# A change to a kernel

A Trainium2 kernel in raw Bass. Each change is traced through the code before it is run; then its result is given, and at the end why.

## The inputs

The reference program's inputs, by name, type and shape:

~~~text
x: float32 [8, 512, 256]
cond_256: float32 [8, 64]
cond_64: float32 [8, 64]
mask_SxS_bk1: bool [512, 512]
L0_cond_Wq: float32 [256, 256]
L0_cond_Wk: float32 [256, 256]
L0_cond_Wv: float32 [256, 256]
L0_cond_Wo: float32 [256, 256]
L0_cond_rms_scale: float32 [256]
L0_cond_Wc: float32 [512, 64]
L0_cond_bc: float32 [512]
L1_cond_rms_w: float32 [256]
L1_cond_wg_W: float32 [256, 8]
L1_cond_wg_b: float32 [8]
L1_cond_gg_W: float32 [64, 8]
L1_cond_gg_b: float32 [8]
L1_cond_W1: float32 [8, 256, 512]
L1_cond_b1: float32 [8, 512]
L1_cond_W2: float32 [8, 512, 512]
L1_cond_b2: float32 [8, 512]
L1_cond_W3: float32 [8, 512, 256]
L1_cond_b3: float32 [8, 256]
L2_cond_input_basis: float32 [64, 256]
L2_cond_mode_to_rank: float32 [64, 64]
L2_cond_output_basis: float32 [64, 256]
L3_cond_q_right: float32 [4, 64]
L3_cond_spectral_gate: float32 [1, 1, 1, 64]
~~~

## The kernel

This version passes the check below. Parts that the changes do not touch are left out, as marked.

~~~python
import numpy as np
from contextlib import ExitStack
import concourse.bass as bass
import concourse.mybir as mybir
F32 = mybir.dt.float32
F32R = mybir.dt.float32r
BF16 = mybir.dt.bfloat16
U8 = mybir.dt.uint8
I32 = mybir.dt.int32
U32 = mybir.dt.uint32
ALU = mybir.AluOpType
ACT = mybir.ActivationFunctionType
AX = mybir.AxisListType
P = 128
B, S, E = 8, 512, 256
H = 16
D = E // H
C = 64
NX = 8
M = 512
KT = E // P
ST = S // P
NT = B * ST
GH = 4
NG = H // GH
GROUPS = B * NG
PARTS = 3
FIRST_SENDS = ((0, 2, 4), (1, 3), (5,)), ((1,), (), (4,))
FIRST_KEY_SENDS = ((0, 0),), ((5, 0), (2, 1), (3, 1))
PAIRS = [(0, 0), (1, 0), (0, 1), (1, 1), (0, 2), (2, 0)]
KQ = len(PAIRS) * D
STACK_STEPS = 3
MASKED = -7.0 * 2.0 ** 125
SHIFTS = 2
FLOOR = -1.0e38
TW = 256
TT = TW // P
TOPK = 2
NTILES = B * S * TOPK // TW + NX - 1
REGION = B * S + TW
NULL_ROW = NX * REGION
LOST_ROW = NULL_ROW + TW
RW = E + 2
KB = 64
BETA = 3
HT = M // P
CW = 512
NS, NL = 5, 4
QD = E // 4
W_COLS = ((0, KT * M), (KT * M, (KT + HT) * M), ((KT + HT) * M, (KT + HT) * M + HT * E))
W_ALL = W_COLS[2][1]
B_ALL = 2 * HT + E
CHUNKS = NX * W_ALL // CW
CHUNK_BUFFERS = 3
WARM = 12
MATRIX_PAUSE = 4
KNOWN = B - 2
EARLY = (KNOWN * S * TOPK - NX * (TW - 1)) // TW
LATE = NTILES - EARLY
assert EARLY % 2 == 0
HALVES = EARLY // 2, (LATE + 1) // 2
TABLE_PARTS = 5
class Signal:
    def __init__(self, sem, events, step=1):
        self.sem, self.value, n = sem, {}, 0
        for event in events:
            n += step
            self.value[event] = n
    def at(self, event):
        return self.sem, self.value[event]
class Count:
    def __init__(self, sem, stages):
        self.sem, self.value, self.n, total = sem, {}, 0, 0
        for stage, steps in stages:
            total += steps
            self.value[stage] = total
    def at(self, stage, before=0):
        return self.sem, self.value[stage] - before
class Queue:
    def __init__(self, engine):
        self.engine, self.seen = engine, {}
    def wait_ge(self, sem, value):
        if value > self.seen.get(sem.name, 0):
            self.seen[sem.name] = value
            self.engine.wait_ge(sem, value)
# ... lines 86 to 88 left out
    for st in range(ST):
# ... lines 90 to 94 left out
    for st in range(ST):
# ... lines 96 to 104 left out
    for st in range(ST):
# ... lines 106 to 148 left out
        for st in range(ST):
# ... lines 150 to 194 left out
def attention_order(out):
    def project_steps(b):
        return [("project", b, qk, half) for qk in range(2) for half in range(2)]
    def value_steps(b):
        steps = [("project_v", b, st) for st in range(ST)]
        for n in reversed(range(STACK_STEPS if b else 0)):
            steps.insert(n + 1, ("stack", b, n))
        return steps
    def finish_steps(b):
        return [("project_o", b, st) for st in range(ST)] + [("chain", b)]
    chains, todo, rests, parted = [], [], [], []
    def work_off():
        step = todo.pop(0)
        if step[0] == "chain":
            chains.append(chain(step[1], out))
        else:
            out.append(step)
            if step[0] == "project":
                rests.append(("rest",) + step[1:])
        if todo and todo[0][0] == "stack":
            work_off()
    for half in range(2):
        for qk in range(2):
# ... lines 218 to 224 left out
        out.append(("send_key", half, 1))
        for qk, part in ((0, 0), (0, 1), (1, 0), (0, 2), (1, 2)):
            out.append(("send", qk, half, part))
    out.extend((("masks", 1), ("constants",)))
    for i in range(GROUPS + 3):
        b = i // NG
        if i % NG == 0 and b + 1 < B:
# ... lines 232 to 236 left out
        for k in range(ST):
            if i % NG == 2 and k == 2 and 0 <= b - 1 < B - 1:
                todo += finish_steps(b - 1)
            g, kt = (i - 2, k - 2) if k > 1 else (i - 3, ST - 2 + k)
            for n in range(GH):
                if i < GROUPS:
                    out.append(("row", i, n, k))
                if k == 0 and n == 0 and 0 <= i - 1 < GROUPS:
                    out.append(("split_maxima", i - 1))
# ... lines 246 to 297 left out
    def fetch(layer, j):
        if j < NTILES:
            out.append(("fetch_weights", layer, j))
    def fetch_rows(j):
        if j < NTILES:
            out.extend((("fetch_rows", j), ("fetch_biases", j)))
    def add_output(j, tt):
        if j >= 0:
            out.append(("add", j, tt))
    def small_step(matrix):
        if next(later, out) is out and matrix:
            next(side, out)
# ... lines 310 to 353 left out
        for st in range(ST):
# ... lines 355 to 358 left out
def stages(order, name):
    return [tuple(at) for step, *at in order if step == name]
def build(nc, d, out):
    with ExitStack() as ctx:
        _build(nc, ctx, d, out)
def _build(nc, ctx, d, out):
    V, A, G, T = nc.vector, nc.scalar, nc.gpsimd, nc.tensor
# ... lines 366 to 369 left out
        def __init__(self):
            self.order = first
        def append(self, step):
            self.order.append(step)
        def extend(self, steps):
            self.order.extend(steps)
    writer = Writer()
    def piece_by_piece():
        for _ in range(MATRIX_PAUSE):
            yield
        for _ in pieces:
            writer.extend(side)
            side.clear()
            yield
        writer.extend(side)
        side.clear()
    def later(chains):
        for rest in chains:
            yield from rest
        for st in range(ST):
            writer.append(("project_o", B - 1, st))
            yield
        yield from chain(B - 1, writer)
# ... lines 393 to 398 left out
    def sb(name, shape, dt=F32):
        return phase.enter_context(nc.sbuf_tensor(name, shape, dt))
    def lasting(name, shape, dt=F32):
        return ctx.enter_context(nc.sbuf_tensor(name, shape, dt))
    bank = [ctx.enter_context(nc.psum_tensor(f"bank{i}", [P, 512], F32)) for i in range(8)]
# ... lines 404 to 412 left out
    with nc.sbuf_tensor("stacks0", [P, 2, H, S], BF16) as stacks0:
        pass
    w0 = lasting("w0", [P, W_ALL // CW, 2, CW], F32R)
    with ExitStack() as before:
        x2T = [before.enter_context(nc.sbuf_tensor(f"x2T{i}", [P, KT, S], F32)) for i in range(2)]
        fin = [before.enter_context(nc.sbuf_tensor(f"fin{i}", [P, ST, E], F32)) for i in range(2)]
        x2b = [before.enter_context(nc.sbuf_tensor(f"x2b{i}", [P, ST, E], F32)) for i in range(NL)]
    upper = lasting("upper", [P, P], BF16)
    ones = lasting("ones", [P, P], BF16)
    xw = lasting("xw", [P, ST, RW])
    rows2 = lasting("rows2", [P, TT, RW])
    biases1 = lasting("biases1", [P, B_ALL])
    x1T = lasting("x1T", [P, KT, S])
    xin = [lasting(f"xin{i}", [P, ST, E]) for i in range(2)]
    osb = lasting("osb", [P, ST, E])
    oT_last = lasting("oT_last", [P, NG // 2, S])
    wo = lasting("wo", [P, NG // 2, E])
    squared = [lasting(f"squared{i}", [P, E], BF16) for i in range(2)]
    gain_shift = [lasting(f"gain_shift{i}", [P, 2 * E]) for i in range(2)]
    gain, shift = ([a[:, n * E:(n + 1) * E] for a in gain_shift] for n in range(2))
    wg = lasting("wg", [P, KT, NX])
# ... lines 434 to 450 left out
    tj = lasting("tj", [P, 2, LATE, NX])
    tv = lasting("tv", [P, 5, LATE])
    loaded = lasting("loaded", [P, NTILES + 2])
    wqk = sb("wqk", [P, 2, KT, E])
    wv = sb("wv", [P, KT, E])
    xT = [sb(f"xT{i}", [P, KT, S]) for i in range(2)]
    parts = [sb(f"parts{i}", [P, 2, PARTS, S], BF16) for i in range(2)]
    rest = [sb(f"rest{i}", [P, S]) for i in range(2)]
    identb = sb("identb", [P, P], BF16)
    mneg = sb("mneg", [P, 2, ST, S], BF16)
    qst = [stacks0[:, 0], sb("qst1", [P, H, S], BF16)]
    kst = [stacks0[:, 1], sb("kst1", [P, H, S], BF16)]
    vaug = [sb(f"vaug{i}", [P, ST, H, D + 1]) for i in range(2)]
    junk = [sb(f"junk{i}", [P, S], BF16) for i in range(2)]
    rowmax = [sb(f"rowmax{i}", [P, GH, ST]) for i in range(2)]
    m2 = [sb(f"m2_{i}", [P, ST, P], BF16) for i in range(2)]
    mrow = [sb(f"mrow{i}", [GH * SHIFTS, S], BF16) for i in range(2)]
    pt = [sb(f"pt{i}", [P, S]) for i in range(12)]
    turned = [sb(f"turned{i}", [P, 16, 32]) for i in range(2)]
    rden = [sb(f"rden{i}", [P, 16]) for i in range(2)]
    oT = [sb("oT0", [P, NG // 2, S]), oT_last]
    mask8 = osb[:, :, :].rearrange("p s e -> p (s e)").bitcast(U8).rearrange("p (a s t) -> p a s t", a=2, s=ST)
    condS = sb("condS", [C + 1, B])
    condw = sb("condw", [C, 3, B])
    before_rows = [a[:, :, :].rearrange("p s c -> p (s c)") for a in (xw, rows2)]
    wc, rmsb, modulations = before_rows[0][0:C + 1, 0:2 * E], before_rows[0][0:B, 2 * E:3 * E], before_rows[1][0:B, 0:2 * E]
    w_parts = [sb(f"w_parts{i}", [P, 2, CW], F32R) for i in range(CHUNK_BUFFERS)]
    phase.close()
    def tile_buffers(i):
        return ([sb(f"rowsT{i}_{n}", [P, KT, TW], F32R) for n in range(2)], [sb(f"hid1_{i}_{n}", [P, HT, TW], F32R) for n in range(2)],
                [sb(f"hid2_{i}_{n}", [P, HT, TW], F32R) for n in range(2)])
    biases, rows = [sb("biases0", [P, B_ALL])], [sb(f"rows{i}", [P, TT, RW]) for i in range(2)]
    full = [sb(f"full{i}", [P, TW]) for i in range(4)]
    first_tile_buffers = tile_buffers(0)
    w = [w0, sb("w1", [P, W_ALL // CW, 2, CW], F32R)]
    rowsT, hid1, hid2 = zip(first_tile_buffers, tile_buffers(1))
    yout = [sb(f"yout{i}", [P, TT, E]) for i in range(2)]
    biases += [biases1] + [sb(f"biases{i}", [P, B_ALL]) for i in range(2, NS)]
    rows += [rows2] + [sb(f"rows{i}", [P, TT, RW]) for i in range(3, NS)]
    quat = sb("quat", [P, KT, E])
    obm = sb("obm", [P, E])
    basis = sb("basis", [P, 2, E])
    ab = [sb(f"ab{i}", [P, KT, E]) for i in range(B)]
    rcob = [sb(f"rcob{i}", [P, 2, E]) for i in range(2)]
    ctx.enter_context(phase)
    scratch = [a[:, :, :].rearrange("p k e -> p (k e)") for a in ab]
    w_flat = [a[:, :, :, :].rearrange("p c n x -> p (c n x)") for a in w]
    x2T_hi, x2T_lo = ([a[:, n * KT * S:(n + 1) * KT * S].rearrange("p (k s) -> p k s", k=KT) for a in w_flat] for n in range(2))
    ab_hi, ab_lo = ([a[:, 2 * KT * S + n * KT * E:2 * KT * S + (n + 1) * KT * E] for a in w_flat] for n in range(2))
    x_dram, xT_dram = d["x"], d["xT"]
    split_dram = nc.dram_tensor("split_parts", (B, 2, PARTS, H // 8 * P, S), BF16, kind="Internal").ap()
    modulation_dram = nc.dram_tensor("modulations", (B, 2 * E), F32, kind="Internal").ap()
    x2_dram = nc.dram_tensor("x2", (B * S + TW, E), F32, kind="Internal").ap()
    split_weights = nc.dram_tensor("split_weights", (NX, P, W_ALL // CW, 2, CW), U32, kind="Internal").ap()
    routed = nc.dram_tensor("routed", (LOST_ROW + P, RW), F32, kind="Internal").ap()
    def sem(name):
        return ctx.enter_context(nc.semaphore(name))
    def signal(name, events, step=1):
        return Signal(sem(name), events, step)
    def of(name):
        return stages(order, name)
# ... lines 512 to 514 left out
    v_projected = signal("v_projected", of("project_v"))
# ... lines 516 to 529 left out
    high = signal("high", projects)
# ... lines 531 to 542 left out
    rows_high = signal("rows_high", of("turn"))
    rectified = signal("rectified", [(n, *at) for s, *at in order for n in (1, 2) if s == f"layer{n}"])
    y_scaled = signal("y_scaled", of("layer3"))
    x2T_whole = signal("x2T_whole", of("turn_x2"))
    x2T_high = signal("x2T_high", of("turn_x2"))
    ab_high = signal("ab_high", [(b,) for b in range(B)])
    rests = signal("rests", of("rest"))
    gains = signal("gains", of("modulation"))
    max_found = signal("max_found", rows_at)
    cleared = signal("cleared", of("clear"))
    normal = Count(sem("normal"), [(at, 3 + at[0] % 2) for at in of("normalise")])
    squares = Signal(sem("squares"), [s for s in order if s[0] in ("square_o", "square_x1")])
    scaled = signal("scaled", of("scale"))
    PICKS = {"gate_max": 1, "gate_norm": 2, "pick": 2, "picked": 2, "index": 1}
# ... lines 557 to 559 left out
    TABLE = 4, 7, 3, 4, 6
    tables = Count(sem("tables"), [(s, TABLE[s[2]] + ((0, 0, 0, 0, 5), (1, 1, 0, 0, 0))[s[1]][s[2]]) for s in order if s[0] == "table"])
    MATRIX = {"gram": 2, "eliminate": 3, "norm": 3, "unit": 1,
              "gate_quat": 1, "right": 4, "left": 2, "spread": 4, "basis_copy": 1, "basis_quat": 5, "basis_done": 1,
              "ranked": 1, "combined": 1}
    ROOT = (1,) + (4,) * BETA
    ORTHOGONAL = (2,) + ROOT[1:] + (3, 3)
    def matrix_steps(s):
        if s[0] in ("orthogonalise", "root"):
            return ORTHOGONAL[s[1]] if s[0] == "orthogonalise" else ROOT[s[2]]
        return MATRIX[s[0]] - (s[0] == "left" and s[2] == 0)
# ... lines 571 to 579 left out
    constants_made = sem("constants_made")
    lows = signal("lows", projects)
    max_split = Count(sem("max_split"), [(at, SHIFTS) for at in of("split_maxima")])
    CHOICE = {"logits": 2, "gate_max": 1, "gate_norm": 1, "pick": 3, "picked": 2, "count": 1, "ranks": 7, "slot": 1, "index": 3,
              "weight": 1}
    gate_pool = Count(sem("gate_pool"), [(s, CHOICE[s[0]] - 2 * (s[0] in ("pick", "picked") and s[2] > 0) + 2 * (s == ("ranks", B - 1))) for s in order if s[0] in CHOICE and s[0::2] != ("weight", 0)])
    w_high = signal("w_high", of("split_chunk"))
    w_low = signal("w_low", of("split_chunk"))
    ROOTED = {"shift_rows": ST, "residual": 2 + 4 * BETA, "normalised": ST, "root_x1": 2 + 4 * BETA}
    rooted = Count(sem("rooted"), [(s, ROOTED[s[0]]) for s in order if s[0] in ROOTED])
    dma_w = [sem(f"dma_weights{i}") for i in range(2)]
    dma_wv, dma_masks = sem("dma_value_weights"), [sem(f"dma_masks{i}") for i in range(2)]
    dma_cond, dma_wo, dma_small, dma_pad = sem("dma_cond"), sem("dma_wo"), sem("dma_small"), sem("dma_pad")
    dma_x = [sem(f"dma_x{i}") for i in range(2)]
    dma_xin = [sem(f"dma_xin{i}") for i in range(2)]
    dma_parts = [sem(f"dma_parts{i}") for i in range(2)]
    dma_stack = [sem(f"dma_stack{i}") for i in range(2)]
# ... lines 597 to 612 left out
    CONSTANTS = 23
    MASKS = 4
    CHANGED = 2 * NTILES
    N_ENDS = NX
    N_SMALL, N_COND, N_WO, N_QUAT = 9, 4, 2 * GH, 7
    PREPARED = 1 + KT + 3
# ... lines 619 to 628 left out
    def evicted(step):
        name, *at = step
        at = tuple(at)
        if name in ("gram", "eliminate", "combined"):
            return matrix.at(step, 1 if name == "gram" else 0)
        return {"project": rests, "project_v": v_ready, "modulation": gains, "maxima_rows": max_rows, "project_o": o_ready,
                "turn_x1": x1T_ready, "gate": logits_ready, "place": ranks_ready, "mixed": mixed_ready, "turn": rows_split,
                "turn_x2": x2T_whole, "last": summed}[name].at(at)
    def misc_bank(step):
        n = misc_place[step]
        return bank[6 + n % 2], n >= 2 and evicted(misc_users[n - 2])
    def hidden_bank(step):
        n = hidden_place[step]
        if n < 4:
            return bank[n], False
        name, *at = hidden_users[n - 4]
        freed = summed.at(tuple(at)) if name == "last" else rectified.at((int(name[-1]), *at))
        return bank[n % 4], freed
    LAST_GROUP = GROUPS - 1
    def chunk_stored(c):
        return dma_split[c % CHUNK_BUFFERS], 16 * (c // CHUNK_BUFFERS + 1)
    def layer_loaded(layer, j):
        return dma_layer[layer][j % 2], 16 * (j // 2 + 1 + (j % 2 == 0))
    def biases_loaded(j):
        return dma_biases[j % NS], 16 * (j // NS + 1)
    def weights_of(j, layer, a, b):
        chunk, first = divmod(W_COLS[layer][0] + a, CW)
        return [w[j % 2][:, chunk, n, first:first + b - a] for n in range(2)]
    def last_product(layer, j):
        return multiplied[layer].at((j, (HT, HT, TT)[layer] - 1))
    def stacks_loaded(queue, b, half):
        if b == 0:
            queue.wait_ge(dma_first[half], 2 * 16 * len(PAIRS))
        else:
            for qk in range(2):
                queue.wait_ge(dma_stack[qk], 16 * len(PAIRS) * b)
    def first_rows(qk, half, part, r):
        assert PAIRS[r][qk] == part
        return ((qst, kst)[qk][0][r:KQ:len(PAIRS), half * (H // 2):(half + 1) * (H // 2), :], parts[qk][:, half, part, :])
    def last_col(b):
        return col_scored.at((b * NG + NG - 1, ST - 1, GH - 1))
    def weighed_all(gi):
        return weighed.at((gi, ST - 1))
# ... lines 672 to 674 left out
    def wide(a):
        return a.unsqueeze(2).to_broadcast([P, ST, NX])
    oh, eq = (gt[:, 4], gt[:, 5]), gt[:, 3]
    def serial(queue, count):
        def step(op, *args, **kw):
            if count.n:
                queue.wait_ge(count.sem, count.n)
            op(*args, **kw).then_inc(count.sem, 1)
            count.n += 1
        return step
    def first_guess(step, O, y, v):
        step(O.tensor_scalar, y.bitcast(I32), v.bitcast(I32), -0.5, float(0x5f3759df), ALU.mult, ALU.add)
    def better_guess(step, O, y, v, tmp):
        step(O.tensor_tensor, tmp, y, y, ALU.mult)
        step(O.tensor_tensor, tmp, tmp, v, ALU.mult)
        step(O.tensor_scalar, tmp, tmp, -0.5, 1.5, ALU.mult, ALU.add)
        step(O.tensor_tensor, y, y, tmp, ALU.mult)
    def inverse_rms(step, O, sums):
        step(O.tensor_scalar, sums[:, 1], sums[:, 0], 1.0 / E, 1e-6, ALU.mult, ALU.add)
        first_guess(step, O, sums[:, 3], sums[:, 1])
        for _ in range(BETA):
            better_guess(step, O, sums[:, 3], sums[:, 1], sums[:, 2])
    def projections_over(queue):
        queue.wait_ge(*v_projected.at((B - 1, ST - 1)))
        queue.wait_ge(*lows.at(projects[-1]))
        for qk in range(2):
            queue.wait_ge(dma_parts[qk], 32 * (B - 1))
    def stacks_over(queue):
        queue.wait_ge(*last_col(B - 1))
        queue.wait_ge(*max_found.at((LAST_GROUP, GH - 1, ST - 1)))
        queue.wait_ge(*max_turned.at((LAST_GROUP,)))
        queue.wait_ge(*cleared.at((LAST_GROUP, 2, 0)))
    def attention_over(queue):
        queue.wait_ge(*max_found.at((LAST_GROUP, GH - 1, ST - 1)))
        queue.wait_ge(*weighed_all(LAST_GROUP))
        queue.wait_ge(*normal.at((LAST_GROUP,)))
        for c in range(CHUNKS - CHUNK_BUFFERS, CHUNKS):
            queue.wait_ge(*chunk_stored(c))
    def sync_program(engine):
        sp = Queue(engine)
        start = nc.sync.dma_start
        def load_x(b):
            if b >= 2:
                sp.wait_ge(*v_projected.at((b - 2, ST - 1)))
            start(xT[b % 2][:, :, :], xT_dram[:, b * S:(b + 1) * S].rearrange("(k p) s -> p k s", p=P)).then_inc(dma_x[b % 2], 16)
        def load_gain(b):
            if b >= 2:
                sp.wait_ge(*rooted.at(("normalised", b - 2)))
            sp.wait_ge(dma_modulations, 16)
            start(gain_shift[b % 2][:, :], modulation_dram[b:b + 1].to_broadcast([P, 2 * E])).then_inc(dma_gain[b % 2], 16)
        def load_xin(b):
            if b >= 2:
                sp.wait_ge(*rooted.at(("normalised", b - 2)))
            start(xin[b % 2][:, :, :], x_dram[b * S:(b + 1) * S, :].rearrange("(j p) e -> p j e", p=P)).then_inc(dma_xin[b % 2], 16)
        start(wqk[:, 0], d["WqT"].rearrange("(k p) e -> p k e", p=P)).then_inc(dma_w[0], 16)
        load_x(0)
        start(wqk[:, 1], d["WkT"].rearrange("(k p) e -> p k e", p=P)).then_inc(dma_w[1], 16)
        start(mask8[:, 0], d["mask"].rearrange("(j p) t -> p j t", p=P)).then_inc(dma_masks[0], 16)
        load_x(1)
        start(wv[:, :, :], d["WvT"].rearrange("(k p) e -> p k e", p=P)).then_inc(dma_wv, 16)
        start(mask8[:, 1], d["maskT"].rearrange("(j p) t -> p j t", p=P)).then_inc(dma_masks[1], 16)
        for step in order:
            name, *at = step
            if name == "send":
                qk, half, part = at
                sp.wait_ge(*(high, middle, lows)[part].at((0, qk, half)))
                for r in FIRST_SENDS[qk][part]:
                    start(*first_rows(qk, half, part, r)).then_inc(dma_first[half], 16)
            elif name == "part" and at[0]:
                b, qk, half = at
                sp.wait_ge(*lows.at((b, qk, half)))
                start(split_dram[b, qk][:, half * P:(half + 1) * P, :].rearrange("n p s -> p n s"),
                      parts[qk][:, half]).then_inc(dma_parts[qk], 16)
# ... lines 748 to 753 left out
                    for r in range(n, len(PAIRS), STACK_STEPS):
                        start((qst, kst)[qk][b % 2][r:KQ:len(PAIRS), :, :].rearrange("d (a h) s -> d a (h s)", a=2),
                              split_dram[b, qk, PAIRS[r][qk]].rearrange("(a d h) s -> d a (h s)", a=2, d=D)).then_inc(dma_stack[qk], 16)
            elif name == "project_v":
                b, st = at
                if st == ST - 1 and b + 2 < B:
                    load_x(b + 2)
            elif name == "constants":
                start(condw[:, 0], d["condT"]).then_inc(dma_cond, 16)
                start(wc[0:C], d["WcT"]).then_inc(dma_cond, 16)
                start(wc[C:C + 1], d["bc"].unsqueeze(0)).then_inc(dma_cond, 16)
                start(rmsb, d["rms_scale"].unsqueeze(0).to_broadcast([B, E])).then_inc(dma_cond, 16)
                for g in range(GH):
                    for u in range(2):
                        start(wo[32 * g + D * u:32 * g + D * u + D],
                              d["WoT"].rearrange("(G u g d) e -> g u d G e", u=2, g=GH, d=D)[g, u]).then_inc(dma_wo, 16)
                load_xin(0)
                for dst, src in ((wg[:, :, :], d["wg_W"].rearrange("(k p) x -> p k x", p=P)),
# ... lines 772 to 888 left out
    def tensor_program(engine):
        pe = Queue(engine)
        def take(bank_and_signal):
            ps, freed = bank_and_signal
            if freed:
                pe.wait_ge(*freed)
            return ps
        def products(ps, weights, factors):
            for k, (w, x) in enumerate(zip(weights, factors)):
                for n, (p, q) in enumerate(((0, 0), (0, 1), (1, 0))):
                    product = T.matmul(ps, w[p], x[q], start=(k == 0 and n == 0), stop=(k == len(weights) - 1 and n == 2))
            return product
        def side_stage(step):
# ... lines 902 to 919 left out
            elif name == "combined":
# ... lines 921 to 925 left out
                for k in range(KT):
                    product = T.matmul(ps[:, k * E:(k + 1) * E], basis[:, b % 2, k * P:(k + 1) * P], rcob[b // 2 % 2][:, 1],
                                       start=True, stop=True)
                product.then_inc(side_pe.sem, 1)
        pe.wait_ge(ident_made, 2)
        for _ in range(WARM):
            T.matmul(bank[0][:, 0:P], ident[:, :], ident[:, :], start=True, stop=True)
        for step in order:
            name, *at = step
            if name == "project":
                b, qk, half = at
                ps = take(misc_bank(step))
                pe.wait_ge(dma_w[qk], 16)
                pe.wait_ge(dma_x[b % 2], 16 * (b // 2 + 1))
                for k in range(KT):
                    product = T.matmul(ps[:, :], wqk[:, qk, k, half * P:(half + 1) * P], xT[b % 2][:, k, :],
                                       start=(k == 0), stop=(k == KT - 1))
                product.then_inc(projected.sem, 1)
            elif name == "project_v":
                b, st = at
                ps = take(misc_bank(step))
                pe.wait_ge(dma_wv, 16)
                for k in range(KT):
                    product = T.matmul(ps[:, 0:E], xT[b % 2][:, k, st * P:(st + 1) * P], wv[:, k, :],
                                       start=(k == 0), stop=(k == KT - 1))
                product.then_inc(v_projected.sem, 1)
            elif name == "modulation":
                ps = take(misc_bank(step))
# ... lines 954 to 1083 left out
            elif name == "turn_x2":
# ... lines 1085 to 1087 left out
                for st in range(ST):
                    product = T.transpose(ps[:, st * P:(st + 1) * P], x2b[b % NL][:, st, k * P:(k + 1) * P], ident[:, :])
                product.then_inc(x2_turned.sem, 1)
            elif name == "last":
                b, st = at
# ... lines 1093 to 1100 left out
    def scalar_program(engine):
        act = Queue(engine)
        def square(sums, src, n):
            if n >= 2:
                act.wait_ge(squares.sem, n - 1)
            A.activation(squared[n % 2][:, :], src, ACT.Square, accum_out=sums).then_inc(squares.sem, 1)
        for step in order:
            name, *at = step
            if name == "project":
# ... lines 1110 to 1115 left out
                elif b:
                    act.wait_ge(dma_parts[qk], 32 * (b - 1))
                A.activation(parts[qk][:, half, 0, :], ps[:, :], ACT.Copy).then_inc(high.sem, 1)
            elif name == "send_key":
                half, n = at
                for r, part in FIRST_KEY_SENDS[n]:
                    act.wait_ge(*(high, middle)[part].at((0, 1, half)))
                    nc.scalar.dma_start(*first_rows(1, half, part, r)).then_inc(dma_first[half], 16)
            elif name == "part":
                b, qk, half = at
                n = project_place[b, qk, half]
                act.wait_ge(*rests.at((b, qk, half)))
                A.activation(parts[qk][:, half, 1, :], rest[n % 2][:, :], ACT.Copy).then_inc(middle.sem, 1)
            elif name == "project_v":
                b, st = at
                ps, _ = misc_bank(step)
                act.wait_ge(*v_projected.at((b, st)))
                if b >= 2:
                    act.wait_ge(*weighed_all((b - 2) * NG + NG - 1))
# ... lines 1135 to 1139 left out
            elif name == "modulation":
                ps, _ = misc_bank(step)
                act.wait_ge(*modulated.at(()))
                A.activation(modulations[:, E:2 * E], ps[0:B, 0:E], ACT.Copy).then_inc(shifts.sem, 1)
            elif name == "maxima_rows":
                gi, = at
                ps, _ = misc_bank(step)
                act.wait_ge(*max_turned.at((gi,)))
                if gi >= 2:
                    act.wait_ge(dma_mrow[gi % 2], 16 * (gi // 2))
                A.activation(mrow[gi % 2][:, :], ps[0:GH * SHIFTS, :], ACT.Copy).then_inc(max_rows.sem, 1)
            elif name == "col":
                gi, kt, hh = at
                n = col_place[gi, kt, hh]
                act.wait_ge(*col_scored.at((gi, kt, hh)))
                if n >= len(pt):
                    act.wait_ge(*weighed.at(cols_at[n - len(pt)][:2]))
                A.activation(pt[n % len(pt)][:, :], bank[3 + n % 2][:, :], ACT.Exp, scale=float(D) ** -0.5).then_inc(exped.sem, 1)
            elif name == "project_o":
                b, st = at
# ... lines 1160 to 1163 left out
                else:
                    act.wait_ge(masks_made, MASKS)
                A.activation(osb[:, st, :], ps[:, 0:E], ACT.Copy).then_inc(o_ready.sem, 1)
            elif name == "square_o":
                b, st = at
# ... lines 1169 to 1176 left out
            elif name == "turn_x1":
                b, k = at
                ps, _ = misc_bank(step)
                act.wait_ge(*x1_turned.at((b, k)))
                if b:
                    act.wait_ge(*gated.at((b - 1,)))
                A.activation(x1T[:, k, :], ps[:, :], ACT.Copy).then_inc(x1T_ready.sem, 1)
            elif name == "logits":
                b, = at
                ps, _ = misc_bank(("gate", b))
# ... lines 1187 to 1189 left out
                A.activation(logits[:, :, :].rearrange("p s x -> p (s x)"), ps[:, 0:(ST + 1) * NX],
                             ACT.Copy).then_inc(logits_ready.sem, 1)
            elif name == "gate_exp":
                b, = at
# ... lines 1194 to 1257 left out
    def vector_program(engine):
# ... lines 1259 to 1262 left out
        def gate_step(op, *args, **kw):
            op(*args, **kw).then_inc(gate_dve.sem, 1)
            gate_n[0] += 1
        def side_stage(step):
# ... lines 1267 to 1323 left out
            elif name == "right":
                i, = at
                R = (((0, 1), (1, 1), (2, 1), (3, 1)), ((1, -1), (0, 1), (3, -1), (2, 1)),
# ... lines 1327 to 1330 left out
            elif name == "left":
                i, k = at
                L = (((0, 1), (1, -1), (2, -1), (3, -1)), ((1, 1), (0, 1), (3, -1), (2, 1)),
# ... lines 1334 to 1366 left out
        def over_tiles(a, n):
            return a.unsqueeze(1).to_broadcast([P, n, NX])
        def over_experts(a, n):
            return a.unsqueeze(2).to_broadcast([P, n, NX])
        for step in order:
            name, *at = step
            if name == "rest":
                b, qk, half = at
                n = project_place[b, qk, half]
                ps, _ = misc_bank(("project", *at))
                dve.wait_ge(*projected.at((b, qk, half)))
                dve.wait_ge(*high.at((b, qk, half)))
                if n >= 2:
                    dve.wait_ge(*lows.at(projects[n - 2]))
                V.tensor_tensor(rest[n % 2][:, :], ps[:, :], parts[qk][:, half, 0, :], ALU.subtract).then_inc(rests.sem, 1)
            elif step == ("masks", 0):
                dve.wait_ge(dma_masks[0], 16)
# ... lines 1384 to 1589 left out
    def gpsimd_program(engine):
# ... lines 1591 to 1595 left out
        def constant(op, *args, **kw):
            if made[0]:
                pool.wait_ge(constants_made, made[0])
            op(*args, **kw).then_inc(constants_made, 1)
            made[0] += 1
        G.memset(ident[:, :], 0.0).then_inc(ident_made, 1)
        pool.wait_ge(ident_made, 1)
        G.affine_select(out=ident[:, :], in_=ident[:, :], compare_op=ALU.not_equal, fill=1.0, base=0, pattern=[[-1, P]],
                        channel_multiplier=1).then_inc(ident_made, 1)
# ... lines 1605 to 1608 left out
        for step in order:
            name, *at = step
            if name == "part":
# ... lines 1612 to 1614 left out
                G.tensor_tensor(parts[qk][:, half, 2, :], rest[n % 2][:, :], parts[qk][:, half, 1, :],
                                ALU.subtract).then_inc(lows.sem, 1)
            elif name == "constants":
                pool.wait_ge(*lows.at((0, 1, 1)))
                constant(G.memset, kst[1][KQ:KQ + SHIFTS, :, :], -1.0)
                for i in range(2):
                    constant(G.memset, m2[i][:, :, :], 0.0)
                constant(G.memset, elim[:, :], 0.0)
# ... lines 1623 to 1638 left out
                constant(G.affine_select, out=below[:, :], in_=below[:, :], compare_op=ALU.is_gt, fill=0.0, base=0,
                         pattern=[[-1, KB]], channel_multiplier=1)
                assert made[0] == CONSTANTS, made
            elif name == "split_chunk":
                c, = at
                n = c % CHUNK_BUFFERS
                pool.wait_ge(dma_chunk[n], 16 * (c // CHUNK_BUFFERS + 1))
                G.tensor_copy(w_parts[n][:, 0], w_parts[n][:, 1].bitcast(F32)).then_inc(w_high.sem, 1)
                pool.wait_ge(*w_high.at((c,)))
                G.tensor_tensor(w_parts[n][:, 1], w_parts[n][:, 1].bitcast(F32), w_parts[n][:, 0].bitcast(F32),
                                ALU.subtract).then_inc(w_low.sem, 1)
            elif name == "shift_rows":
                b, = at
# ... lines 1652 to 1764 left out
def kernel(**inputs):
# ... lines 1766 to 1771 left out
    def columns(b):
        return b.reshape(NX, M // P, P).transpose(0, 2, 1)
    def pairs(c):
        return c.reshape(B // 2, 2 * C).T
    def by_halves(m):
        return m.reshape(E, 2, H // 2, D).transpose(0, 1, 3, 2).reshape(E, E)
    def rows_of(m):
        return m.reshape(NX, m.shape[1] // P, P, m.shape[2]).transpose(0, 2, 1, 3).reshape(NX, P, -1)
# ... lines 1780 to 1794 left out
    d = {n[3:]: nc.dram_tensor(n, v.shape, mybir.dt.from_np(v.dtype), kind="ExternalInput").ap()
         for n, v in arrays.items()}
    out = nc.dram_tensor("out", (B * S, E), F32, kind="ExternalOutput").ap()
# ... lines 1798 to 1801 left out
~~~

## The check

Each version is built for the chip and then run in the instruction-level simulator with its race detector on. The run must end, and the outputs must be finite and agree with the reference within bounds. A version can fail by a data race, a semaphore race, a deadlock, NaN or inf, wrong values, a read of memory that it has not written, or a refusal by the build. The simulator fills memory that was never written with NaN and refuses most reads of bytes that still belong to an earlier tile.

## Change 1, to the kernel above

~~~diff
--- before.py
+++ after.py
@@ -225,7 +225,9 @@
         out.append(("send_key", half, 1))
         for qk, part in ((0, 0), (0, 1), (1, 0), (0, 2), (1, 2)):
             out.append(("send", qk, half, part))
-    out.extend((("masks", 1), ("constants",)))
+    out.extend((("masks", 1), ("load_x", 1)))
+    out.extend(("split_weights", n) for n in range(3))
+    out.append(("constants",))
     for i in range(GROUPS + 3):
         b = i // NG
         if i % NG == 0 and b + 1 < B:
@@ -239,6 +241,12 @@
                 todo += finish_steps(b - 1)
             g, kt = (i - 2, k - 2) if k > 1 else (i - 3, ST - 2 + k)
             for n in range(GH):
+                if n == 0 and i % NG == 3 and k == 0 and b + 2 < B:
+                    out.append(("load_x", b + 2))
+                if n == 3 and i == k == 0:
+                    out.extend(("split_x", 1, half) for half in range(KT))
+                if n == 1 and i % NG == 3 and k >= ST - KT and b + 2 < B:
+                    out.append(("split_x", b + 2, k - ST + KT))
                 if i < GROUPS:
                     out.append(("row", i, n, k))
                 if k == 0 and n == 0 and 0 <= i - 1 < GROUPS:
@@ -420,14 +428,12 @@
     upper = lasting("upper", [P, P], BF16)
     ones = lasting("ones", [P, P], BF16)
     xw = lasting("xw", [P, ST, RW])
-    rows2 = lasting("rows2", [P, TT, RW])
-    biases1 = lasting("biases1", [P, B_ALL])
     x1T = lasting("x1T", [P, KT, S])
     xin = [lasting(f"xin{i}", [P, ST, E]) for i in range(2)]
     osb = lasting("osb", [P, ST, E])
     oT_last = lasting("oT_last", [P, NG // 2, S])
     wo = lasting("wo", [P, NG // 2, E])
-    squared = [lasting(f"squared{i}", [P, E], BF16) for i in range(2)]
+    squared = lasting("squared", [P, E], BF16)
     gain_shift = [lasting(f"gain_shift{i}", [P, 2 * E]) for i in range(2)]
     gain, shift = ([a[:, n * E:(n + 1) * E] for a in gain_shift] for n in range(2))
     wg = lasting("wg", [P, KT, NX])
@@ -451,11 +457,11 @@
     tj = lasting("tj", [P, 2, LATE, NX])
     tv = lasting("tv", [P, 5, LATE])
     loaded = lasting("loaded", [P, NTILES + 2])
-    wqk = sb("wqk", [P, 2, KT, E])
-    wv = sb("wv", [P, KT, E])
-    xT = [sb(f"xT{i}", [P, KT, S]) for i in range(2)]
+    wqk, wv = ([sb(f"{name}{n}", shape, F32R) for n in range(2)] for name, shape in (("wqk", [P, 2, KT, E]), ("wv", [P, KT, E])))
+    xT = [sb(f"xT{n}", [P, KT, S], F32R) for n in range(2)]
     parts = [sb(f"parts{i}", [P, 2, PARTS, S], BF16) for i in range(2)]
-    rest = [sb(f"rest{i}", [P, S]) for i in range(2)]
+    rests_of = sb("rest", [P, 2, S])
+    rest = [rests_of[:, n] for n in range(2)]
     identb = sb("identb", [P, P], BF16)
     mneg = sb("mneg", [P, 2, ST, S], BF16)
     qst = [stacks0[:, 0], sb("qst1", [P, H, S], BF16)]
@@ -464,35 +470,40 @@
     junk = [sb(f"junk{i}", [P, S], BF16) for i in range(2)]
     rowmax = [sb(f"rowmax{i}", [P, GH, ST]) for i in range(2)]
     m2 = [sb(f"m2_{i}", [P, ST, P], BF16) for i in range(2)]
-    mrow = [sb(f"mrow{i}", [GH * SHIFTS, S], BF16) for i in range(2)]
-    pt = [sb(f"pt{i}", [P, S]) for i in range(12)]
+    mrows = sb("mrows", [2 * 32, S], BF16)
+    mrow = [mrows[32 * i:32 * i + GH * SHIFTS] for i in range(2)]
+    pts = sb("pt", [P, 12, S])
+    pt = [pts[:, n] for n in range(12)]
     turned = [sb(f"turned{i}", [P, 16, 32]) for i in range(2)]
     rden = [sb(f"rden{i}", [P, 16]) for i in range(2)]
     oT = [sb("oT0", [P, NG // 2, S]), oT_last]
     mask8 = osb[:, :, :].rearrange("p s e -> p (s e)").bitcast(U8).rearrange("p (a s t) -> p a s t", a=2, s=ST)
     condS = sb("condS", [C + 1, B])
     condw = sb("condw", [C, 3, B])
-    before_rows = [a[:, :, :].rearrange("p s c -> p (s c)") for a in (xw, rows2)]
+    before_rows = [a[:, :, :].rearrange("p s c -> p (s c)") for a in (xw, x1T)]
     wc, rmsb, modulations = before_rows[0][0:C + 1, 0:2 * E], before_rows[0][0:B, 2 * E:3 * E], before_rows[1][0:B, 0:2 * E]
     w_parts = [sb(f"w_parts{i}", [P, 2, CW], F32R) for i in range(CHUNK_BUFFERS)]
     phase.close()
     def tile_buffers(i):
         return ([sb(f"rowsT{i}_{n}", [P, KT, TW], F32R) for n in range(2)], [sb(f"hid1_{i}_{n}", [P, HT, TW], F32R) for n in range(2)],
                 [sb(f"hid2_{i}_{n}", [P, HT, TW], F32R) for n in range(2)])
-    biases, rows = [sb("biases0", [P, B_ALL])], [sb(f"rows{i}", [P, TT, RW]) for i in range(2)]
+    biases, rows = [sb(f"biases{i}", [P, B_ALL]) for i in range(2)], [sb(f"rows{i}", [P, TT, RW]) for i in range(3)]
     full = [sb(f"full{i}", [P, TW]) for i in range(4)]
     first_tile_buffers = tile_buffers(0)
     w = [w0, sb("w1", [P, W_ALL // CW, 2, CW], F32R)]
     rowsT, hid1, hid2 = zip(first_tile_buffers, tile_buffers(1))
     yout = [sb(f"yout{i}", [P, TT, E]) for i in range(2)]
-    biases += [biases1] + [sb(f"biases{i}", [P, B_ALL]) for i in range(2, NS)]
-    rows += [rows2] + [sb(f"rows{i}", [P, TT, RW]) for i in range(3, NS)]
+    biases += [sb(f"biases{i}", [P, B_ALL]) for i in range(2, NS)]
+    rows += [sb(f"rows{i}", [P, TT, RW]) for i in range(3, NS)]
     quat = sb("quat", [P, KT, E])
     obm = sb("obm", [P, E])
     basis = sb("basis", [P, 2, E])
     ab = [sb(f"ab{i}", [P, KT, E]) for i in range(B)]
     rcob = [sb(f"rcob{i}", [P, 2, E]) for i in range(2)]
     ctx.enter_context(phase)
+    whole_w = [pts[:, n].rearrange("p (k e) -> p k e", k=KT) for n in range(3)]
+    first_x = pts[:, 3:3 + KT]
+    w_parts_of = [(wqk[0][:, 0], wqk[1][:, 0]), (wqk[0][:, 1], wqk[1][:, 1]), (wv[0][:, :, :], wv[1][:, :, :])]
     scratch = [a[:, :, :].rearrange("p k e -> p (k e)") for a in ab]
     w_flat = [a[:, :, :, :].rearrange("p c n x -> p (c n x)") for a in w]
     x2T_hi, x2T_lo = ([a[:, n * KT * S:(n + 1) * KT * S].rearrange("p (k s) -> p k s", k=KT) for a in w_flat] for n in range(2))
@@ -543,9 +554,11 @@
     rows_high = signal("rows_high", of("turn"))
     rectified = signal("rectified", [(n, *at) for s, *at in order for n in (1, 2) if s == f"layer{n}"])
     y_scaled = signal("y_scaled", of("layer3"))
+    x_high = signal("x_high", of("split_x"))
     x2T_whole = signal("x2T_whole", of("turn_x2"))
     x2T_high = signal("x2T_high", of("turn_x2"))
     ab_high = signal("ab_high", [(b,) for b in range(B)])
+    x_low = signal("x_low", of("split_x"))
     rests = signal("rests", of("rest"))
     gains = signal("gains", of("modulation"))
     max_found = signal("max_found", rows_at)
@@ -583,6 +596,8 @@
     CHOICE = {"logits": 2, "gate_max": 1, "gate_norm": 1, "pick": 3, "picked": 2, "count": 1, "ranks": 7, "slot": 1, "index": 3,
               "weight": 1}
     gate_pool = Count(sem("gate_pool"), [(s, CHOICE[s[0]] - 2 * (s[0] in ("pick", "picked") and s[2] > 0) + 2 * (s == ("ranks", B - 1))) for s in order if s[0] in CHOICE and s[0::2] != ("weight", 0)])
+    weights_high = signal("weights_high", of("split_weights"))
+    weights_low = signal("weights_low", of("split_weights"))
     w_high = signal("w_high", of("split_chunk"))
     w_low = signal("w_low", of("split_chunk"))
     ROOTED = {"shift_rows": ST, "residual": 2 + 4 * BETA, "normalised": ST, "root_x1": 2 + 4 * BETA}
@@ -590,7 +605,7 @@
     dma_w = [sem(f"dma_weights{i}") for i in range(2)]
     dma_wv, dma_masks = sem("dma_value_weights"), [sem(f"dma_masks{i}") for i in range(2)]
     dma_cond, dma_wo, dma_small, dma_pad = sem("dma_cond"), sem("dma_wo"), sem("dma_small"), sem("dma_pad")
-    dma_x = [sem(f"dma_x{i}") for i in range(2)]
+    dma_x = sem("dma_x")
     dma_xin = [sem(f"dma_xin{i}") for i in range(2)]
     dma_parts = [sem(f"dma_parts{i}") for i in range(2)]
     dma_stack = [sem(f"dma_stack{i}") for i in range(2)]
@@ -714,9 +729,9 @@
         sp = Queue(engine)
         start = nc.sync.dma_start
         def load_x(b):
-            if b >= 2:
-                sp.wait_ge(*v_projected.at((b - 2, ST - 1)))
-            start(xT[b % 2][:, :, :], xT_dram[:, b * S:(b + 1) * S].rearrange("(k p) s -> p k s", p=P)).then_inc(dma_x[b % 2], 16)
+            if b:
+                sp.wait_ge(*lows.at((b - 1, 1, 1)))
+            start(rests_of[:, :, :] if b else first_x, xT_dram[:, b * S:(b + 1) * S].rearrange("(k p) s -> p k s", p=P)).then_inc(dma_x, 16)
         def load_gain(b):
             if b >= 2:
                 sp.wait_ge(*rooted.at(("normalised", b - 2)))
@@ -726,12 +741,11 @@
             if b >= 2:
                 sp.wait_ge(*rooted.at(("normalised", b - 2)))
             start(xin[b % 2][:, :, :], x_dram[b * S:(b + 1) * S, :].rearrange("(j p) e -> p j e", p=P)).then_inc(dma_xin[b % 2], 16)
-        start(wqk[:, 0], d["WqT"].rearrange("(k p) e -> p k e", p=P)).then_inc(dma_w[0], 16)
+        start(whole_w[0], d["WqT"].rearrange("(k p) e -> p k e", p=P)).then_inc(dma_w[0], 16)
         load_x(0)
-        start(wqk[:, 1], d["WkT"].rearrange("(k p) e -> p k e", p=P)).then_inc(dma_w[1], 16)
+        start(whole_w[1], d["WkT"].rearrange("(k p) e -> p k e", p=P)).then_inc(dma_w[1], 16)
         start(mask8[:, 0], d["mask"].rearrange("(j p) t -> p j t", p=P)).then_inc(dma_masks[0], 16)
-        load_x(1)
-        start(wv[:, :, :], d["WvT"].rearrange("(k p) e -> p k e", p=P)).then_inc(dma_wv, 16)
+        start(whole_w[2], d["WvT"].rearrange("(k p) e -> p k e", p=P)).then_inc(dma_wv, 16)
         start(mask8[:, 1], d["maskT"].rearrange("(j p) t -> p j t", p=P)).then_inc(dma_masks[1], 16)
         for step in order:
             name, *at = step
@@ -754,10 +768,8 @@
                     for r in range(n, len(PAIRS), STACK_STEPS):
                         start((qst, kst)[qk][b % 2][r:KQ:len(PAIRS), :, :].rearrange("d (a h) s -> d a (h s)", a=2),
                               split_dram[b, qk, PAIRS[r][qk]].rearrange("(a d h) s -> d a (h s)", a=2, d=D)).then_inc(dma_stack[qk], 16)
-            elif name == "project_v":
-                b, st = at
-                if st == ST - 1 and b + 2 < B:
-                    load_x(b + 2)
+            elif name == "load_x":
+                load_x(*at)
             elif name == "constants":
                 start(condw[:, 0], d["condT"]).then_inc(dma_cond, 16)
                 start(wc[0:C], d["WcT"]).then_inc(dma_cond, 16)
@@ -935,19 +947,32 @@
             if name == "project":
                 b, qk, half = at
                 ps = take(misc_bank(step))
-                pe.wait_ge(dma_w[qk], 16)
-                pe.wait_ge(dma_x[b % 2], 16 * (b // 2 + 1))
-                for k in range(KT):
-                    product = T.matmul(ps[:, :], wqk[:, qk, k, half * P:(half + 1) * P], xT[b % 2][:, k, :],
-                                       start=(k == 0), stop=(k == KT - 1))
+                columns = slice(half * P, (half + 1) * P)
+                if b == 0:
+                    pe.wait_ge(dma_w[qk], 16)
+                    pe.wait_ge(dma_x, 16)
+                    for k in range(KT):
+                        product = T.matmul(ps[:, :], whole_w[qk][:, k, columns], first_x[:, k, :], start=(k == 0), stop=(k == KT - 1))
+                else:
+                    pe.wait_ge(*weights_low.at((qk,)))
+                    pe.wait_ge(*x_low.at((b, KT - 1)))
+                    product = products(ps[:, :], [[part[:, qk, k, columns] for part in wqk] for k in range(KT)],
+                                       [[part[:, k, :] for part in xT] for k in range(KT)])
                 product.then_inc(projected.sem, 1)
             elif name == "project_v":
                 b, st = at
                 ps = take(misc_bank(step))
-                pe.wait_ge(dma_wv, 16)
-                for k in range(KT):
-                    product = T.matmul(ps[:, 0:E], xT[b % 2][:, k, st * P:(st + 1) * P], wv[:, k, :],
-                                       start=(k == 0), stop=(k == KT - 1))
+                tokens = slice(st * P, (st + 1) * P)
+                if b == 0:
+                    pe.wait_ge(dma_wv, 16)
+                    pe.wait_ge(dma_x, 16)
+                    for k in range(KT):
+                        product = T.matmul(ps[:, 0:E], first_x[:, k, tokens], whole_w[2][:, k, :], start=(k == 0), stop=(k == KT - 1))
+                else:
+                    pe.wait_ge(*weights_low.at((2,)))
+                    pe.wait_ge(*x_low.at((b, KT - 1)))
+                    product = products(ps[:, 0:E], [[part[:, k, tokens] for part in xT] for k in range(KT)],
+                                       [[part[:, k, :] for part in wv] for k in range(KT)])
                 product.then_inc(v_projected.sem, 1)
             elif name == "modulation":
                 ps = take(misc_bank(step))
@@ -1101,9 +1126,9 @@
     def scalar_program(engine):
         act = Queue(engine)
         def square(sums, src, n):
-            if n >= 2:
-                act.wait_ge(squares.sem, n - 1)
-            A.activation(squared[n % 2][:, :], src, ACT.Square, accum_out=sums).then_inc(squares.sem, 1)
+            if n:
+                act.wait_ge(squares.sem, n)
+            A.activation(squared[:, :], src, ACT.Square, accum_out=sums).then_inc(squares.sem, 1)
         for step in order:
             name, *at = step
             if name == "project":
@@ -1116,6 +1141,12 @@
                 elif b:
                     act.wait_ge(dma_parts[qk], 32 * (b - 1))
                 A.activation(parts[qk][:, half, 0, :], ps[:, :], ACT.Copy).then_inc(high.sem, 1)
+            elif name == "split_x":
+                b, k = at
+                act.wait_ge(dma_x, 16 * (b + 1))
+                if b > 1:
+                    act.wait_ge(*v_projected.at((b - 1, ST - 1)))
+                A.activation(xT[0][:, k, :], rest[k], ACT.Copy).then_inc(x_high.sem, 1)
             elif name == "send_key":
                 half, n = at
                 for r, part in FIRST_KEY_SENDS[n]:
@@ -1151,6 +1182,9 @@
             elif name == "col":
                 gi, kt, hh = at
                 n = col_place[gi, kt, hh]
+                if n == 0:
+                    act.wait_ge(*weights_low.at((2,)))
+                    act.wait_ge(*v_projected.at((0, ST - 1)))
                 act.wait_ge(*col_scored.at((gi, kt, hh)))
                 if n >= len(pt):
                     act.wait_ge(*weighed.at(cols_at[n - len(pt)][:2]))
@@ -1180,6 +1214,8 @@
                 act.wait_ge(*x1_turned.at((b, k)))
                 if b:
                     act.wait_ge(*gated.at((b - 1,)))
+                else:
+                    act.wait_ge(dma_modulations, 16)
                 A.activation(x1T[:, k, :], ps[:, :], ACT.Copy).then_inc(x1T_ready.sem, 1)
             elif name == "logits":
                 b, = at
@@ -1370,7 +1406,11 @@
             return a.unsqueeze(2).to_broadcast([P, n, NX])
         for step in order:
             name, *at = step
-            if name == "rest":
+            if name == "split_x":
+                b, k = at
+                dve.wait_ge(*x_high.at((b, k)))
+                V.tensor_tensor(xT[1][:, k, :], rest[k], xT[0][:, k, :].bitcast(F32), ALU.subtract).then_inc(x_low.sem, 1)
+            elif name == "rest":
                 b, qk, half = at
                 n = project_place[b, qk, half]
                 ps, _ = misc_bank(("project", *at))
@@ -1616,6 +1656,7 @@
                                 ALU.subtract).then_inc(lows.sem, 1)
             elif name == "constants":
                 pool.wait_ge(*lows.at((0, 1, 1)))
+                pool.wait_ge(*weights_low.at((2,)))
                 constant(G.memset, kst[1][KQ:KQ + SHIFTS, :, :], -1.0)
                 for i in range(2):
                     constant(G.memset, m2[i][:, :, :], 0.0)
@@ -1639,6 +1680,13 @@
                 constant(G.affine_select, out=below[:, :], in_=below[:, :], compare_op=ALU.is_gt, fill=0.0, base=0,
                          pattern=[[-1, KB]], channel_multiplier=1)
                 assert made[0] == CONSTANTS, made
+            elif name == "split_weights":
+                n, = at
+                high, low = w_parts_of[n]
+                pool.wait_ge(*((dma_wv, 16) if n == 2 else (dma_w[n], 16)))
+                G.tensor_copy(high, whole_w[n]).then_inc(weights_high.sem, 1)
+                pool.wait_ge(*weights_high.at((n,)))
+                G.tensor_tensor(low, whole_w[n], high.bitcast(F32), ALU.subtract).then_inc(weights_low.sem, 1)
             elif name == "split_chunk":
                 c, = at
                 n = c % CHUNK_BUFFERS
~~~

### Trace

1. Diff in order.
 - attention_order: `load_x` 1, `split_weights` 0..2 before `constants`; `load_x` b+2 at i%4==3, k=0; `split_x` 1 at i=k=0, n=3; `split_x` b+2 at i%4==3, k=2,3.
 - lasting: rows2 and biases1 removed, squared single.
 - phase buffers: wqk, wv, xT become F32R high/low pairs; rest is one tensor; mrows [64,S]; pts [P,12,S].
 - modulations move onto x1T. Tile-phase biases/rows are reordered. whole_w and first_x alias pts 0..4.
 - signals x_high, x_low, weights_high, weights_low; one dma_x.
 - SP load_x; PE project and project_v; ACT square, split_x, first col guard, turn_x1 guard; DVE split_x; Pool constants guard and split_weights.

2. dma_x. `load_x(b)` waits `lows.at((b-1,1,1))`. Could load 1's early increments meet load 0's wait of 16? lows(0,1,1) follows the Pool read of rest, which follows `projected`, and PE had waited for 16. For b=2 the wait is 48, and load 3 waits on lows(2,1,1), which sits behind x_low(2,1). Only one load is in flight.

3. rest bytes. The load for b overwrites both halves. Readers of the old contents are ACT `part` (middle) and Pool `part` (lows, which reads parts 1 that middle produces). lows(b-1,1,1) is the last of four, so both halves are free. The new x is read by ACT (`x_high`) and DVE (`x_low`). The next DVE write of rest waits `projected`, and PE waited `x_low.at((b, KT-1))`. This place is ordered from both sides.

4. xT. At b=1 nothing read xT before. At b=2 ACT waits v_projected(1,3), which PE issues after the projects of 1; matmuls complete in program order, as the Trainium skill states for TensorE. DVE writes xT[1] after x_high, so it inherits that wait. At b=7 the wait is v_projected(6,3). It closes.

5. Does the order of steps make a cycle? If ("project",1,..) stood ahead of ("split_x",1,..), ACT would wait on `projected` while PE waits on x_low. The work_off sites and the seeding of todo are left out. For b+2≥2 the split stands in the group before the i%4==0 group that queues its projects; split 1 and the position of project_v(b+1,3) rest on unseen lines. No cycle can be shown.

6. pts aliasing. whole_w is pt 0..2 and first_x is pt 3..4, 1024 fp32 per weight against [KT,E] = 512: each pts entry has S=512 elements, and KT*E=512, so one entry per weight fits. x needs 2*512 and takes two entries. Readers are PE project(0) and project_v(0), and Pool split_weights. The first exp waits `weights_low.at((2,))` and `v_projected.at((0, ST - 1))`; pt[1..11] follow on the same ACT queue. Every pt write is behind the last reader.

7. Pool split_weights. `high, low = w_parts_of[n]` makes `high` a local of gpsimd_program. Would another use of the signal `high` break? The `part` branch there has three hidden lines: its unpacking, n, and room for one wait. It needs parts 1, so that wait must cover middle; nothing printed uses `high` in that function. `high.bitcast(F32)` is written first and waited through weights_high.

8. Operands. high and low are written as F32R by Pool, ACT and DVE, then both matmul operands are F32R. project: lhsT [128,128], rhs [128,512], one bank. project_v: [128,128] by [128,256]. In `products` start is set only at k=0,n=0 and stop at k=1,n=2: six products, one group. The DVE and Pool inputs start at partition 0. mrow[1] starts at partition 32 with 8 rows, an ACT output; legal.

9. modulations on x1T. ACT and DVE write it, SP stores it. ACT `turn_x1` for b=0 now waits dma_modulations 16 before overwriting; later ones wait gated. xw's aliases are unchanged. square: with one buffer, n=1 waits squares≥1, n=2 waits 2. Ordered.

10. Overlay in the attention region, bytes from its start. New: wqk/wv 0-12288, xT -20480, parts -32768, rest -36864, identb -37120, mneg -45312, qst1 -61696, kst1 -78080, vaug -86784, junk -88832, rowmax -88960, m2 -91008, mrows -92032, pt -116608, turned -120704, rden -120832, oT0 -124928, cond, w_parts -137344. Tile side, about: biases0,1 -2112, rows0..2 -8304, full -12400, first tile buffers -32880, w1 -65648, second tile buffers -86128, yout -90224, biases2..4 -93392, rows3,4 -97520, quat/obm/basis -102640, ab -119024, rcob -123120. Everything through the first tile buffers ends inside rest, whose users `projections_over` covers (v_projected last, lows last, dma_parts). biases1 and rows2 join that region. w1 again starts in rest and ends before kst1. The later buffers meet vaug, junk, m2, pt, turned and oT0, much as before. The call sites of the guards are left out.

11. Lasting overlay, which shifts by about 3632 bytes (2064+1056+512). Offsets now: xw -4640, x1T -8736, xin -16928, osb -21024, oT_last -25120, wo -27168, squared -27680, gain_shift -31776, wg -31840. x2b[3] spans 28672-32768. Before, it met wo, squared and part of gain_shift0; now it also meets gain_shift1, wg and 928 bytes of the buffers in lines 434-450. gain_shift and wg are dead once all batches are routed. If ident lay in those 928 bytes, `turn_x2` would break; those declarations are hidden, so nothing printed shows that.

12. Space. Attention phase: 137344 against 132224 bytes, +5120; lasting about -3632, net about +1.5 KiB. Printed lasting is 64608 plus tj 1472, tv 460, loaded 164, giving about 204048 with the phase, against about 212,800. Lines 434-450 are missing, so the total cannot be formed; about 8.8 KB remains for ident, elim, gate tables and similar small tensors.

13. Weighing. Every new printed access has an ordering line. The riskiest new access is the first exp into pt[0], over weights still being read; the two waits at `n == 0` close it. Residual doubts are the hidden lasting buffers under x2b[3], the order of split_x 1, and the space. The forecast is a pass.

Verdict before the run: it passes the check (chance of passing: 71 in 100).

### Result

The version passed the check. It also gave the right result on a Trainium2 chip.

## Why change 1 passed

A near version failed with a data race:

~~~text
RaceCondition: Serialization hazard (Pool instruction with Q7 core 6 writing SBUF partitions 96-111 then Pool instruction with Q7 core 0 writing SBUF partitions 96-111): the earlier instruction is Pool instruction #20 and engine Pool is only synchronized with Pool instructions through #19 when the current instruction issues; two Q7 cores both reading, or both writing, the same 16 SBUF partitions at the same time can corrupt data and hang the Pool engine (seen on trn2 hardware). Make the Pool engine wait for the earlier instruction's completion before it issues the current one.
Earlier instruction:
[cut]
~~~

From that version to this one:

~~~diff
--- before.py
+++ after.py
@@ -1657,4 +1657,5 @@
             elif name == "constants":
                 pool.wait_ge(*lows.at((0, 1, 1)))
+                pool.wait_ge(*weights_low.at((2,)))
                 constant(G.memset, kst[1][KQ:KQ + SHIFTS, :, :], -1.0)
                 for i in range(2):
~~~

The place most easily broken is the join on the Pool queue between the new `split_weights` steps and `constants`. The change appends three `split_weights` steps directly before `("constants",)`. The Pool instruction just ahead of that step's first constant is therefore the `G.tensor_tensor(low, ...)` for n = 2. It covers 128 partitions from start 0, so its core 6 writes 96-111. That step's first constant is `constant(G.memset, kst[1][KQ:KQ + SHIFTS, :, :], -1.0)`. With KQ = 6 * 16 = 96 it starts at partition 96, where counting from the start partition gives core 0.

Different bytes do not help. By the message, two Q7 cores both writing the same 16 partitions at once is itself the hazard, and Pool must wait for the earlier completion before it issues. The Trainium skill also says consecutive Pool instructions are no barrier between cores.

The line that closes it is `pool.wait_ge(*weights_low.at((2,)))`. The near version differs only by lacking it. Its message gives core 6 then core 0 on 96-111, with Pool synchronized only through #19; the pair is likely these two instructions. The helper's own wait does not cover that `G.tensor_tensor`, because it waits on `constants_made`, which only constants raise. In the kernel before the change, `lows.at((0, 1, 1))` named the last printed Pool step before `constants`. After the insertion it names one further back.

The trace in hindsight. The forecast was right, but the reasons miss the real risk. Step 1 lists the "Pool constants guard"; no later step tests it, and step 7 checks the names in `split_weights` and its inner wait on `weights_high`, not what follows it on the Pool queue. Step 13 picks the first exp into pt[0] as riskiest.

Step 6 is false in "1024 fp32 per weight": each weight is KT * E = 2 * 256 = 512 elements per partition. Step 10 is false in "ends before kst1": w1 spans about 32880 to 65648 and kst1 61696 to 78080, so w1 ends about 4,000 bytes inside kst1. Step 11's "now it also meets" is loose: by its own offsets wo ends at 27168 and squared at 27680, so x2b[3], from 28672, no longer meets either.

Steps 5, 10, 11 and 12 left doubts on left-out lines. The pass settles, for the check, the order of `split_x` 1, the overlays including those under x2b[3], and the space. The chip run separately gave the right result.

To carry over. When Pool instructions are inserted ahead of one that starts at another partition, such as 96, check that the existing wait still covers the instruction now just ahead of it, even where the two touch different tensors.
